# A change to a kernel

A Trainium2 kernel in raw Bass. Each change is traced through the code before it is run; then its result is given, and at the end why.

## The inputs

From the reference program:

~~~python
kernel_name = 'mk_prb_d1_jaxref_r4_01e920'
_drawn_inputs = setup_inputs
def setup_inputs(seed: int=0):
    np.random.seed(seed)
    _w = jnp.asarray
    def _L0_attn_setup():
        import jax, jax.numpy as jnp
        import numpy as np
        B, N, C = (2, 512, 256)
        H = 16
        D = C // H
        key = jax.random.key(seed)
        ks = jax.random.split(key, 5)
        s = 0.02
        return {'x': jax.random.normal(ks[0], (B, N, C), dtype=jnp.float32), 'qkv_w': jax.random.normal(ks[1], (C, 3 * C), dtype=jnp.float32) * s, 'qkv_b': jax.random.normal(ks[2], (3 * C,), dtype=jnp.float32) * s, 'proj_w': jax.random.normal(ks[3], (C, C), dtype=jnp.float32) * s, 'proj_b': jax.random.normal(ks[4], (C,), dtype=jnp.float32) * s}
    _L0_attn_in = _L0_attn_setup()
    def _L0_ffn_setup():
        import jax, jax.numpy as jnp
        import numpy as np
        DIM = 256
        HIDDEN = 768
        SCALE = 1.0 / 127.0
        def _dequant(w_int, dtype):
            return w_int.astype(dtype) * jnp.asarray(SCALE, dtype)
        key = jax.random.key(seed)
        k_x, k_g, k_u, k_d = jax.random.split(key, 4)
        x = jax.random.normal(k_x, (4, 512, DIM), dtype=jnp.float32)
        w_gate = jax.random.randint(k_g, (HIDDEN, DIM), -127, 128, dtype=jnp.int32)
        w_up = jax.random.randint(k_u, (HIDDEN, DIM), -127, 128, dtype=jnp.int32)
        w_down = jax.random.randint(k_d, (DIM, HIDDEN), -127, 128, dtype=jnp.int32)
        return {'x': x, 'w_gate': w_gate, 'w_up': w_up, 'w_down': w_down}
    _L0_ffn_in = _L0_ffn_setup()
    _d = {'L0_attn_x': _L0_attn_in['x'], 'L0_attn_qkv_w': _L0_attn_in['qkv_w'], 'L0_attn_qkv_b': _L0_attn_in['qkv_b'], 'L0_attn_proj_w': _L0_attn_in['proj_w'], 'L0_attn_proj_b': _L0_attn_in['proj_b'], 'L0_ffn_w_gate': _L0_ffn_in['w_gate'], 'L0_ffn_w_up': _L0_ffn_in['w_up'], 'L0_ffn_w_down': _L0_ffn_in['w_down']}
    _x0 = _d['L0_attn_x']
    _d['L0_attn_x'] = jax.random.normal(jax.random.fold_in(jax.random.key(seed), 1), (8, 512, 256), dtype=_x0.dtype)
    del _x0
    return _d
def setup_inputs(seed=0):
    import zlib
    import numpy as np
    out = dict(_drawn_inputs(seed))
    spreads = {}
    factors = {'L0_attn_qkv_w': 64.0,
     'L0_attn_qkv_b': 64.0,
     'L0_attn_proj_w': 64.0,
     'L0_attn_proj_b': 64.0}
    for name, (base, spread) in spreads.items():
        noise = np.random.default_rng([zlib.crc32(name.encode()), seed]).standard_normal(out[name].shape)
        drawn = base * np.exp(spread * noise) if base else spread * noise
        out[name] = jnp.asarray(drawn.astype(out[name].dtype))
    for name, factor in factors.items():
        out[name] = (out[name] * factor).astype(out[name].dtype)
    return out
~~~

## The kernel

This version passes the check below. Parts that the changes do not touch are left out, as marked.

~~~python
from contextlib import ExitStack
import concourse.bass as bass
from concourse import mybir
F32 = mybir.dt.float32
F32R = mybir.dt.float32r
I32 = mybir.dt.int32
ALU = mybir.AluOpType
ACT = mybir.ActivationFunctionType
AX_X = mybir.AxisListType.X
P = 128
ROWS = 8
TOK = 512
NT = TOK // P
C = 256
KC = C // P
HEADS = 16
HD = C // HEADS
HG = 4
NG = HEADS // HG
PAIRS = HEADS // 2
HID = 768
KH = HID // P
STEPS = NG * NT
LEAD = 6
SCALE = float(HD) ** -0.5
QUANT = 1.0 / 127.0
EPS = 1e-5
HALF = 64
STACK = 3 * HD
WITH_MAX = STACK + 2
CHUNK_BANKS = 3
WARM_UP = 8
SPREADS = 4
STACK_LOADS = 4
HIGH_AT = (0, 1)
HIGHS_IN_DRAM = (slice(0, 3, 2), slice(1, 3))
LOW_IN_DRAM = (1, 0)
BUSY_AFTER_LAST = 6
STEADY = [
    (0, 0, "up", 4, 0, (2,)), (0, 0, "gate", 4, 0, (0,)),
    (1, 0, "v", 1, 0, (1, 2)),
    (2, 0, "up", 5, 0, (1,)), (2, 0, "gate", 5, 0, (0,)), (2, 0, "max", 1, 0, (2,)),
    (3, 0, "proj", 0, -1, (2, 1)),
    (4, 0, "q", 0, 1, (0, 2)),
    (5, 0, "k", 0, 1, (1, 0)),
    (6, 0, "proj", 1, -1, (2, 1)), (6, 0, "max", 2, 0, (0,)),
    (7, 0, "q", 1, 1, (2, 0)),
    (8, 0, "k", 1, 1, (1, 2)),
    (9, 0, "down", 0, 0, (0, 1)),
    (10, 0, "down", 1, 0, (1, 2)), (10, 0, "max", 3, 0, (0,)),
    (11, 0, "up", 0, 1, (1,)), (11, 0, "gate", 0, 1, (0,)),
    (12, 0, "up", 1, 1, (2,)), (12, 0, "gate", 1, 1, (1,)),
    (13, 0, "up", 2, 1, (0,)), (13, 0, "gate", 2, 1, (2,)),
    (14, 0, "up", 3, 1, (1,)), (14, 0, "gate", 3, 1, (0,)), (14, 0, "max", 0, 1, (2,)),
    (15, 0, "v", 0, 1, (2, 1)),
]
ENDS = {"up": (0, 1)}
TWELFTHS = 12
TOGETHER = {("up", i): ("gate", i) for i in range(KH)}
IN_PARTS = tuple((kind, i) for kind in ("v", "q", "k", "proj") for i in range(2))
WPREP = ("wgate", "wup", "wdown")
FIRST_IN_ORDER = [
    (0, 0, "xn", 0, 1), (0, 0, "xn", 1, 1), (1, 0, "q", 0, 1), (1, 2, "k", 0, 1),
# ... lines 64 to 72 stand in the diff
    (15, 1, "v", 0, 1), (15, 2, "up", 3, 1),
]
FIRST = [c + ((n % CHUNK_BANKS,),) for n, c in enumerate(FIRST_IN_ORDER)]
def any_chunk(like, kind, i):
    return True
def is_max(like, kind, i):
    return kind == "max"
def in_parts(like, kind, i):
    return like >= 0 and (kind, i) in IN_PARTS
def freed_by_act(like, kind, i):
    return kind in ("v", "up") or like >= 0 and kind in ("q", "k", "proj")
def freed_by_dve(like, kind, i):
    return in_parts(like, kind, i) or kind != "max" and not freed_by_act(like, kind, i)
def first_on_act(like, kind, i):
    return kind == "gate" or like == -1 and kind in ("xn", "q", "k") + WPREP
SPLITS = (("xn", 0), ("xn", 1), ("q", 0), ("k", 0), ("q", 1), ("k", 1))
WHOLE_AT = {item: n % 2 for n, item in enumerate(SPLITS)}
SQUARES_AFTER = (("k", 1), ("up", 0), ("wdown", 2))
DECISION_AFTER = ("v", 0)
STATS_AT = ((8, 1), (9, 1), (9, 2), (10, 1))
AVERAGE_AT = (10, 2)
RESID_AT = ((8, 0), (9, 0))
ROW1_STATS_AT = ((4, 2), (5, 1), (5, 2), (6, 1))
ROW1_AVERAGE_AT = (13, 2)
PROJ_LOW_AT = (12, 0)
TURN_AT = ((13, 1), (14, 1))
ROW1_TURN_AT = ((0, 1), (0, 2))
TOKENS_SPLIT_AT = ((2, 1), (3, 1))
HIGH_DELAY = 5
FIRST_HIGH_DELAY = 2
SLOTS = 3
LEAVE, INVERT, DIVIDE, RETURN, HIGH, LOW = 1, 2, 2, 4, 5, 5
class Row:
    def __init__(self, at, like):
        self.at, self.like = at, like
    def has(self, offset):
        return 0 <= self.like + offset < ROWS
def chunks_of(like):
    if like < 0:
        return FIRST
    return [c for c in STEADY if 0 <= like + c[4] < ROWS and not (like == ROWS and c[2] == "proj")]
def rows_of(engine, step):
    step(Row(-1, -1))
    step(Row(0, 0))
    with engine.Fori(1, ROWS - 2) as b:
        step(Row(b, 1))
    step(Row(ROWS - 2, ROWS - 2))
    step(Row(ROWS - 1, ROWS - 1))
    step(Row(ROWS, ROWS))
def count(row, which, chunk=None, kind=None, index=None):
    like = row.like
    mine = chunks_of(like)
    if chunk is None:
        (chunk,) = [c for c in mine if c[2:4] == (kind, index)]
    total = sum(which(r, *c[2:4]) for r in range(-1, like) for c in chunks_of(r))
    total += sum(which(like, *c[2:4]) for c in mine[:mine.index(chunk) + 1])
    return total + sum(which(0, *c[2:4]) for c in STEADY) * (row.at - like)
def chunk_named(like, kind, index):
    (chunk,) = [c for c in chunks_of(like) if c[2:4] == (kind, index)]
# ... lines 132 to 138 left out
def halved_up_to(row, chunk):
    before = sum(len(halved_of(r)) for r in range(row.like)) + halved_of(row.like).index(chunk) + 1
    return before + len(halved_of(1)) * (row.at - row.like)
def users_before(row, chunk):
    users = []
    for bank in chunk[5]:
        mine = chunks_of(row.like)
        for back in range(row.like + 2):
            r = Row(row.at - back, row.like - back)
            found = [c for c in (chunks_of(r.like) if back else mine[:mine.index(chunk)]) if bank in c[5]]
# ... lines 149 to 152 left out
def build(nc, x, qkv_w, qkv_b, proj_w, proj_b, w_gate, w_up, w_down, out):
# ... lines 154 to 156 left out
    q_spread = nc.dram_tensor("q_spread", [C, 3, TOK], F32, kind="Internal").ap()
    x_turned = nc.dram_tensor("x_turned", [C, TOK], F32, kind="Internal").ap()
    k_spread = nc.dram_tensor("k_spread", [C, 3, TOK], F32, kind="Internal").ap()
    with ExitStack() as ctx:
# ... lines 161 to 164 left out
        def sem(name):
            return ctx.enter_context(nc.semaphore(name))
# ... lines 167 to 176 left out
        xn = sb("xn", [P, NT, C])
# ... lines 178 to 180 left out
        moments = sb("moments", [P, NT, 2])
        rstd = sb("rstd", [P, NT])
        minus_half = sb("minus_half", [P, NT])
        eps = sb("eps", [P, NT])
        xn_t = [sb(f"xn_t{i}", [P, KC, TOK], F32R) for i in "hl"]
        qk_parts = [sb(f"qk_parts{i}", [P, 2, 2, TOK], F32R) for i in range(KC)]
        ot_parts = sb("ot_parts", [P, KC, 2, TOK], F32R)
        q_stack = sb("q_stack", [P, PAIRS, TOK], F32R)
        k_stack = sb("k_stack", [P, PAIRS, TOK], F32R)
        v_ones = sb("v_ones", [P, NT, HEADS, 2 * HD])
        probs = sb("probs", [P, 2, HG, TOK])
        neg_max = sb("neg_max", [P, 2, 2, 2 * NT])
        max_t = [sb(f"max_t{i}", [HG * NT, P], F32R) for i in "hl"]
        low_squares = sb("low_squares", [P, 3])
        all_exact = sb("all_exact", [1, 1], I32)
        o_blocks = sb("o_blocks", [P, TOK // 32, 2 * HD])
        inv_sum = sb("inv_sum", [P, TOK // 32])
        o_norm = sb("o_norm", [P, TOK // 32, 2, HD])
        ot = sb("ot", [P, TOK])
        v_part = sb("v_part", [P, TOK])
        p_part = sb("p_part", [P, KC, TOK])
        gated = sb("gated", [P, 2, TOK])
        hid = sb("hid", [P, 2, TOK])
        hid_t = [sb(f"hid_t{i}", [P, KH, TOK], F32R) for i in "hl"]
        resid = sb("resid", [P, NT, C])
        raw = probs[:, :, :, :].rearrange("p a h n -> p (a h n)")
        raw_qkv = raw[:, 0:KC * 3 * C].rearrange("p (k n) -> p k n", k=KC)
        raw_p = raw[:, KC * 3 * C:KC * 4 * C].rearrange("p (k n) -> p k n", k=KC)
        raw_g = raw[:, KC * 4 * C:KC * 4 * C + KH * C]
        raw_u = v_ones[:, :, :, :].rearrange("p a h n -> p (a h n)")[:, 0:KH * C]
        raw_d = sb("raw_d", [P, KH * C])[:, :]
        whole = raw_d[:, 0:2 * TOK].rearrange("p (a n) -> p a n", a=2)
        w_last = raw_d[:, 2 * TOK:2 * TOK + C]
        st_bank = ps("st_bank", [P, 2, TOK])
        s_bank = ps("s_bank", [P, 2, TOK])
        o_bank = ps("o_bank", [P, TOK])
        dense = ps("dense", [P, CHUNK_BANKS, TOK])
        w_in = [sem(f"w_in_{n}") for n in ("qkv", "p", "g", "u", "d")]
        qk_bias_in = sem("qk_bias_in")
        v_bias_in = sem("v_bias_in")
        v_bias_wide = sem("v_bias_wide")
        v_bias_projected = sem("v_bias_projected")
        p_bias_ready = sem("p_bias_ready")
        bias_in = sem("bias_in")
        x0_in = [sem(f"x0_in{i}") for i in range(2)]
        x_in = sem("x_in")
        resid_in = [sem(f"resid_in{i}") for i in range(2)]
        spread = [sem(f"spread{i}") for i in range(KC)]
        stack_in = [sem(f"stack_in{g}") for g in range(NG)]
        max_in = [sem(f"max_in{g}") for g in range(NG)]
        out_done = [sem(f"out_done{i}") for i in range(2)]
        ident_zero = sem("ident_zero")
        ident_ready = sem("ident_ready")
        const_pool = sem("const_pool")
        ones_ready = sem("ones_ready")
        v_ones_ready = sem("v_ones_ready")
        w_high = sem("w_high")
        w_low = sem("w_low")
        w_float = sem("w_float")
        w_down_float = sem("w_down_float")
        w_p_low = sem("w_p_low")
        squares_done = sem("squares_done")
        squares_sum = sem("squares_sum")
        exact_known = sem("exact_known")
        st_done = sem("st_done")
        exp_done = sem("exp_done")
        s_done = sem("s_done")
        max_done = sem("max_done")
        pv_done = sem("pv_done")
        o_left = sem("o_left")
        inv_done = sem("inv_done")
        even_divided = sem("even_divided")
        odd_divided = sem("odd_divided")
        ot_done = sem("ot_done")
        ot_high = sem("ot_high")
        ot_low0 = sem("ot_low0")
        ot_low1 = sem("ot_low1")
        last_left = sem("last_left")
        last_inv = sem("last_inv")
        last_divided = sem("last_divided")
        last_ot = sem("last_ot")
        w_last_in = sem("w_last_in")
        last_projected = sem("last_projected")
        last_added = sem("last_added")
        dense_done = sem("dense_done")
        act_done = sem("act_done")
        act_free = sem("act_free")
        dve_free = sem("dve_free")
        split_high = sem("split_high")
        split_low = sem("split_low")
        max_high = sem("max_high")
        max_low = sem("max_low")
        hid_product = sem("hid_product")
        hid_high = sem("hid_high")
        hid_low = sem("hid_low")
        half_made = sem("half_made")
        stats_done = sem("stats_done")
        moments_done = sem("moments_done")
# ... lines 279 to 287 left out
        def left_at(row, step, slot, delay, groups=range(NG)):
# ... lines 289 to 291 left out
            for g in groups:
                for back in (0, 1):
                    r = Row(row.at - back, row.like - back)
                    if r.has(0) and SLOTS * (NT * (g + 1) - STEPS * back) == at:
# ... lines 296 to 304 left out
        def wait_freed(engine, row, chunk, bank=None):
            if chunk[2] == "max":
                engine.wait_ge(max_low, count(row, is_max, chunk))
            elif freed_by_act(row.like, *chunk[2:4]) and (not in_parts(row.like, *chunk[2:4]) or bank == chunk[5][0]):
                engine.wait_ge(act_free, count(row, freed_by_act, chunk))
            else:
                engine.wait_ge(dve_free, count(row, freed_by_dve, chunk))
# ... lines 312 to 315 left out
        def splits_at(row, step, slot):
            if row.like == -1:
                return []
            items = [("xn", n) for n in range(KC) if (step, slot) == TOKENS_SPLIT_AT[n] and row.has(0) and row.has(1)]
            if slot == 1:
                items += [c[2:4] for c in chunks_at(row, step - 1, 0) if c[2:4] in SPLITS]
            return [(item, len(SPLITS) * row.at + SPLITS.index(item)) for item in items]
        def gates_at(row, step, slot):
            if row.like == -1:
                return [c for c in chunks_at(row, step, slot) if c[2] == "gate"]
            return [c for c in chunks_at(row, step, 0) if c[2] == "gate" and slot == 2]
        def ups_first(row, step, slot):
            ups = [c[3] for c in chunks_at(row, step, slot) if c[2] == "up"]
            return [c for c in chunks_of(row.like) if c[2] == "gate" and c[3] in ups]
        def hidden_at(row, step, slot):
            found = []
            for back in (1, 0):
                r = Row(row.at - back, row.like - back)
                if -1 <= r.like <= ROWS:
                    before = SLOTS * (STEPS * back + step) + slot - (FIRST_HIGH_DELAY if r.like < 0 else HIGH_DELAY)
                    found += [(r, c) for c in chunks_of(r.like) if c[2] == "up" and SLOTS * c[0] + c[1] == before]
            return found
        def number(row, kind, index):
            return count(row, lambda like, k, i: k == kind, kind=kind, index=index)
# ... lines 340 to 353 left out
        def measured_at(row, step, slot):
            if row.like == -1 and (step, slot) in ROW1_STATS_AT:
                return ROW1_STATS_AT.index((step, slot)), 1
            if row.has(0) and row.has(2) and (step, slot) in STATS_AT:
                return STATS_AT.index((step, slot)), row.at + 2
            return None
        def turned_at(row, step, slot):
            if row.like == 0 and (step, slot) in ROW1_TURN_AT:
                return ROW1_TURN_AT.index((step, slot)), 1
            if row.has(0) and row.has(2) and (step, slot) in TURN_AT:
                return TURN_AT.index((step, slot)), row.at + 2
            return None
        def averaged_at(row, step, slot):
            if row.like == -1 and (step, slot) == ROW1_AVERAGE_AT:
                return 1
            if row.has(0) and row.has(2) and (step, slot) == AVERAGE_AT:
                return row.at + 2
            return None
        def weight_place(kind, i):
            w = {"wgate": w_g, "wup": w_u, "wdown": w_d}[kind]
            if kind == "wdown":
                return w, (slice(None), slice(2 * i, 2 * i + 2), slice(None))
            return w, (slice(None), slice(None), slice(C * i, C * (i + 1)))
        @block.sync
        def _(sp):
            def load_x(at):
                for q in range(NT):
                    sp.dma_start(xn[32 * q:32 * (q + 1), :, :], x_blocks[at, q]).then_inc(x_in, 16)
            def turn(at):
                sp.wait_ge(turn_done, KC * at)
                places = x_turned.rearrange("(b r) (q n) -> q r b n", r=32, q=NT)
                for q in range(NT):
                    sp.dma_start(places[q], xn[32 * q:32 * (q + 1), :, :].rearrange("p t c -> p (t c)").rearrange(
                        "p (b n) -> p b n", n=P)).then_inc(turned_out, 16)
                sp.wait_ge(turned_out, 16 * NT * at)
                sp.dma_start(xn_wide, x_turned.rearrange("(k p) n -> p k n", p=P)).then_inc(turned_in, 16)
            def raw_weight(n, dst, src):
                sp.dma_start(dst, src).then_inc(w_in[n], 16)
            def spread_heads(row, kind, i):
                to, which = (q_spread, 0) if kind == "q" else (k_spread, 1)
                mine = to[P * i:P * (i + 1)]
                if row.like == -1:
                    sp.wait_ge(act_done, count(row, first_on_act, kind=kind, index=i))
                else:
                    sp.wait_ge(split_high, len(SPLITS) * row.at + SPLITS.index((kind, i)) + 1)
                high = qk_parts[i][:, which, HIGH_AT[which], :].bitcast(F32)
                sp.dma_start(mine[:, HIGHS_IN_DRAM[which]],
                             high.unsqueeze(1).broadcast_to([P, 2, TOK])).then_inc(spread[i], 16)
                if row.like == -1:
                    sp.wait_ge(dve_free, count(row, freed_by_dve, kind=kind, index=i))
                else:
                    sp.wait_ge(split_low, len(SPLITS) * row.at + SPLITS.index((kind, i)) + 1)
                sp.dma_start(mine[:, LOW_IN_DRAM[which]],
                             qk_parts[i][:, which, 1 - HIGH_AT[which], :].bitcast(F32)).then_inc(spread[i], 16)
            def load_later_weights():
                raw_weight(4, raw_d.bitcast(I32).rearrange("p (k n) -> p k n", n=HID),
                           w_down.rearrange("(k p) n -> p k n", p=P))
                raw_weight(1, raw_p, proj_w.rearrange("(k p) n -> p k n", p=P))
                sp.dma_start(v_bias[:, :], qkv_b[2 * C:3 * C].rearrange("(k p) -> p k", p=P),
                             allow_slow_non_contiguous=True).then_inc(v_bias_in, 16)
                sp.dma_start(p_bias[:, :], proj_b.partition_broadcast(P)).then_inc(bias_in, 16)
            def heads_spread(row, i):
                if row.like >= 0:
# ... lines 417 to 425 stand in the diff
                        both = parts[P * (g // 2):P * (g // 2 + 1)].rearrange("(p r e d) a n -> r e (d a) p n", p=2, r=2,
                                                                             e=2)[:, g % 2]
# ... lines 428 to 433 stand in the diff
                for part in range(2):
                    at = STACK + part
                    sp.dma_start(q_stack[at:at + HALF + 1:HALF, 2 * g:2 * g + 2].bitcast(F32),
                                 max_t[part][:, :].bitcast(F32)).then_inc(max_in[g], 16)
            def store(row, half):
                tiles = slice(half * NT // 2, (half + 1) * NT // 2)
                sp.wait_ge(bias_in, 16)
                sp.wait_ge(projected, KC * (row.at - 1) + half + 1)
                sp.dma_start(out_rows[row.at - 1, :, tiles], resid[:, tiles, :]).then_inc(out_done[half], 16)
            def load_resid(row, half):
                tiles = slice(half * NT // 2, (half + 1) * NT // 2)
                if row.has(-1):
                    sp.wait_ge(bias_in, 16)
                    sp.wait_ge(out_done[half], 16 * row.at)
                sp.dma_start(resid[:, tiles, :], x_rows[row.at, :, tiles]).then_inc(resid_in[half], 16)
            def step(row):
                if row.like == -1:
                    for half in range(2):
                        tiles = slice(half * NT // 2, (half + 1) * NT // 2)
                        sp.dma_start(xn[:, tiles, :], x_rows[0, :, tiles]).then_inc(x0_in[half], 16)
                    sp.dma_start(qk_bias[:, :], qkv_b[0:2 * C].rearrange("(k p) -> p k", p=P),
                                 allow_slow_non_contiguous=True).then_inc(qk_bias_in, 16)
                    raw_weight(0, raw_qkv, qkv_w.rearrange("(k p) n -> p k n", p=P))
                    raw_weight(2, raw_g.bitcast(I32).rearrange("p (k n) -> p k n", n=C),
                               w_gate.rearrange("(k p) n -> p k n", p=P))
                    raw_weight(3, raw_u.bitcast(I32).rearrange("p (k n) -> p k n", n=C),
                               w_up.rearrange("(k p) n -> p k n", p=P))
# ... lines 461 to 470 stand in the diff
                if row.has(0):
                    load_max(row, 1)
                if row.has(0) and row.has(-1):
                    store(row, 0)
                if row.has(1):
                    spread_heads(row, "q", 0)
                if row.has(0):
# ... lines 478 to 489 stand in the diff
                if row.has(0):
                    load_resid(row, 1)
                if row.has(1):
                    spread_heads(row, "q", 1)
                if row.has(1):
                    spread_heads(row, "k", 1)
                    load_stack(row, 1)
                if row.has(1):
                    heads_spread(row, 1)
                if row.has(0):
                    load_max(row, 3)
                if row.like == -1:
                    load_stack(row, 2)
                    load_stack(row, 3)
                    load_max(row, 0)
                elif row.has(1):
                    load_stack(row, 2)
                    load_max(row, 0)
                    if row.has(2):
                        turn(row.at + 2)
                    load_stack(row, 3)
                if row.like == ROWS:
                    for tiles in (slice(0, 2), slice(2, 3), slice(3, 4)):
                        sp.wait_ge(last_added, tiles.stop)
                        sp.dma_start(out_rows[row.at - 1, :, tiles],
                                     resid[:, tiles, :]).then_inc(out_done[tiles.start // 2], 16)
                    sp.wait_ge(out_done[0], 16 * ROWS)
                    sp.wait_ge(out_done[1], 16 * (ROWS + 1))
            rows_of(sp, step)
        @block.gpsimd
        def _(pool):
            nc.gpsimd.memset(ident[:, :], 0.0).then_inc(ident_zero, 1)
            pool.wait_ge(ident_zero, 1)
            nc.gpsimd.affine_select(out=ident[:, :], in_=ident[:, :], compare_op=ALU.not_equal, fill=1.0, base=0,
                                    pattern=[[-1, P]], channel_multiplier=1).then_inc(ident_ready, 1)
            nc.gpsimd.memset(minus_half[:, :], -0.5)
            nc.gpsimd.memset(eps[:, :], EPS).then_inc(const_pool, 1)
            nc.gpsimd.memset(k_stack[:, :, :].bitcast(F32), 1.0).then_inc(ones_ready, 1)
            pool.wait_ge(const_pool, 1)
            def deviation(number):
                pool.wait_ge(moments_done, NT * (number + 1))
                nc.gpsimd.tensor_tensor(rstd[:, :], moments[:, :, 1], eps[:, :], ALU.add).then_inc(var_done, 1)
                pool.wait_ge(var_done, number + 1)
                nc.gpsimd.tensor_tensor(rstd[:, :], rstd[:, :], minus_half[:, :], ALU.pow).then_inc(rstd_done, 1)
            def normalise(row, number):
                pool.wait_ge(const_pool, 1)
                pool.wait_ge(rstd_done, number + 1)
                if row.like >= 0:
                    pool.wait_ge(split_low, len(SPLITS) * row.at + SPLITS.index(("xn", 1)) + 1)
                for t in range(NT):
                    nc.gpsimd.tensor_scalar(xn_blocks[:, :, t, :], xn[:, t, :].rearrange("p (b r) -> p b r", r=32), moments[:, t, 0:1], rstd[:, t:t + 1],
                                            ALU.subtract, ALU.mult).then_inc(xn_done, 1)
            def hidden_product(row, chunk):
                m = chunk[3]
                (up,) = [c for c in chunks_of(row.like) if c[2:4] == ("up", m)]
                wait_freed(pool, row, up)
# ... lines 546 to 548 left out
            def hidden_low(row, chunk):
                m = chunk[3]
                pool.wait_ge(hid_high, number(row, "up", m))
                nc.gpsimd.tensor_tensor(hid_t[1][:, m, :], gated[:, m % 2, :], hid_t[0][:, m, :].bitcast(F32),
                                        ALU.subtract).then_inc(hid_low, 1)
            def split_into_low(item, n):
                kind, i = item
                pool.wait_ge(split_high, n + 1)
                if kind == "xn":
                    both, high, low = xn_wide[:, i, :], xn_t[0][:, i, :], xn_t[1][:, i, :]
                else:
                    both = whole[:, WHOLE_AT[kind, i], :]
                    which = 0 if kind == "q" else 1
                    high, low = (qk_parts[i][:, which, at, :] for at in (HIGH_AT[which], 1 - HIGH_AT[which]))
                nc.gpsimd.tensor_tensor(low, both, high.bitcast(F32), ALU.subtract).then_inc(split_low, 1)
# ... lines 564 to 570 left out
            def add_projection(row, chunk):
                i = chunk[3]
                pool.wait_ge(act_free, count(row, freed_by_act, chunk))
                pool.wait_ge(dve_free, count(row, freed_by_dve, chunk))
                both = resid[:, 2 * i:2 * i + 2, :]
                nc.gpsimd.tensor_tensor(both, p_part[:, i, :].rearrange("p (t c) -> p t c", t=2), both, ALU.add
# ... lines 577 to 582 left out
            def step(row):
                if row.like == -1:
                    deviation(0)
                    pool.wait_ge(dense_done, count(row, any_chunk, kind="wup", index=2))
                    nc.gpsimd.memset(v_ones[:, :, :, :], 1.0).then_inc(v_ones_ready, 1)
                for s in range(STEPS):
                    for slot in range(SLOTS):
# ... lines 590 to 596 left out
                        if row.has(0) and (s, slot) in RESID_AT:
                            half = RESID_AT.index((s, slot))
# ... lines 599 to 614 left out
                        for chunk in gates_at(row, s, slot) if row.has(0) else ups_first(row, s, slot):
# ... lines 616 to 622 left out
        def _(act):
# ... lines 624 to 635 left out
            def take(row, chunk):
                _, _, kind, i, offset, _ = chunk
                bank = halves(dense[:, chunk[5][0], :]) if in_parts(row.like, kind, i) else bank_of(chunk)
                act.wait_ge(dense_done, count(row, any_chunk, chunk))
                if kind in ("q", "k") and row.has(0):
                    n = len(SPLITS) * row.at + SPLITS.index((kind, i))
# ... lines 642 to 645 left out
                elif kind == "xn":
                    nc.scalar.activation(halves(xn_t[0][:, i, :]), bank, ACT.Copy).then_inc(act_done, 1)
                elif kind in ("q", "k"):
# ... lines 649 to 652 left out
                elif kind == "v":
                    if row.has(0):
                        if row.like > 0 or i == 0:
                            act.wait_ge(dve_free, count(Row(row.at - 1 + (i == 0), row.like - 1 + (i == 0)), freed_by_dve,
                                                        kind="v", index=1 - i))
# ... lines 658 to 663 left out
                elif kind == "proj":
# ... lines 665 to 667 left out
                elif kind == "max":
                    places = dense[0:HG * NT, chunk[5][0], 0:P]
                    if count(Row(row.like, row.like), is_max, chunk) > 1:
                        act.wait_ge(max_in[(i - 1) % NG], 32 * (row.at + (1 if i else 0) + offset))
                    nc.scalar.activation(max_t[0][:, :], places, ACT.Copy).then_inc(max_high, 1)
                elif kind == "gate":
# ... lines 674 to 677 left out
                elif kind == "up":
# ... lines 679 to 685 left out
            def split_into_high(row, item, n):
                kind, i = item
                if kind == "xn":
                    act.wait_ge(turned_in, 16 * (row.at + 1))
                    act.wait_ge(dense_done, count(row, any_chunk, kind="gate", index=KH - 1))
                    both, high = xn_wide[:, i, :], xn_t[0][:, i, :]
                else:
                    wait_freed(act, row, chunk_named(row.like, kind, i))
                    both = whole[:, WHOLE_AT[kind, i], :]
# ... lines 695 to 697 left out
                nc.scalar.activation(high, both, ACT.Copy).then_inc(split_high, 1)
            def square_lows(n):
                kind, w = (("wgate", w_g), ("wup", w_u), ("wdown", w_d))[n]
                act.wait_ge(dve_free, count(Row(-1, -1), freed_by_dve, kind=kind, index=2))
# ... lines 702 to 708 left out
            def attention_high(row, g):
                i = g // 2
                act.wait_ge(ot_done, 2 * row.at + i + 1)
                if row.has(-1):
                    act.wait_ge(dense_done, count(row, any_chunk, kind="proj", index=1))
                nc.scalar.activation(ot_parts[:, i, 0, :], ot[:, :], ACT.Copy).then_inc(ot_high, 1)
            def hidden_high(row, chunk):
                m = chunk[3]
                act.wait_ge(hid_product, number(row, "up", m))
                nc.scalar.activation(hid_t[0][:, m, :], gated[:, m % 2, :], ACT.Copy).then_inc(hid_high, 1)
            def step(row):
                if row.like == -1:
                    split_high_of_weights(0, w_qkv[0][:, :, 0:C], raw_qkv[:, :, 0:C])
                for s in range(STEPS):
                    for slot in range(SLOTS):
                        if row.has(0) and slot in (0, 2):
# ... lines 725 to 729 left out
                        for chunk in sorted(chunks_at(row, s, slot), key=lambda c: row.has(0) and c[2] != "max"):
                            if chunk[2] not in ("gate", "down"):
                                take(row, chunk)
                            if row.like == -1 and chunk[2] == "gate":
                                take(row, chunk)
                            if row.like == -1 and chunk[2:4] == ("xn", 1):
                                split_high_of_weights(0, w_qkv[0][:, :, C:3 * C], raw_qkv[:, :, C:3 * C])
                            if row.like == -1 and chunk[2:4] == ("gate", 1):
# ... lines 738 to 740 left out
                            if row.like == -1 and chunk[2:4] in SQUARES_AFTER:
                                square_lows(SQUARES_AFTER.index(chunk[2:4]))
                        if row.has(0):
# ... lines 744 to 749 left out
        def _(dve):
            def statistics(t):
                nc.vector.bn_stats(stats[:, t, :], xn[:, t, :]).then_inc(stats_done, 1)
            def statistics_done(number):
                dve.wait_ge(stats_done, NT * (number + 1))
            def turn_blocks(half, number):
                dve.wait_ge(xn_done, NT * (number + 1))
                n = C // 64
                nc.vector.transpose(xn[:, 2 * half:2 * half + 2, :].rearrange("p t c -> p (t c)"),
                                    xn_blocks[:, n * half:n * (half + 1), :, :].rearrange("p b t r -> p (b t r)")
                                    ).then_inc(turn_done, 1)
            def normalise_first():
                dve.wait_ge(rstd_done, 1)
                for t in range(NT):
                    nc.vector.tensor_scalar(xn[:, t, :], xn[:, t, :], moments[:, t, 0:1], rstd[:, t:t + 1],
# ... lines 765 to 768 left out
            def maxima(row, s, half):
                g, pair, qt, n, ahead = pair_ahead(row, s, half)
                dve.wait_ge(s_done, n + 1)
                nc.vector.tensor_reduce(neg_max[:, g % 2, :, NT * pair + qt], score_bank(row, half)[:, :, :], AX_X,
                                        ALU.max, negate=True).then_inc(max_done, 1)
            def take(row, chunk):
                _, _, kind, i, offset, _ = chunk
                bank = bank_of(chunk)
                if first_on_act(row.like, kind, i):
                    dve.wait_ge(act_done, count(row, first_on_act, chunk))
                else:
                    dve.wait_ge(dense_done, count(row, any_chunk, chunk))
                if kind == "xn":
                    nc.vector.tensor_tensor(halves(xn_t[1][:, i, :]), bank, halves(xn_t[0][:, i, :].bitcast(F32)),
                                            ALU.subtract).then_inc(dve_free, 1)
                elif kind in ("q", "k"):
# ... lines 785 to 790 left out
                elif kind == "gate":
                    part = halves(gated[:, i % 2, :])
                    nc.vector.scalar_tensor_tensor(part, part, 1.0, bank, ALU.add, ALU.mult).then_inc(dve_free, 1)
                elif kind == "down":
                    dve.wait_ge(resid_ready, NT * row.at + 2 * i + 2)
                    both = resid[:, 2 * i:2 * i + 2, :]
                    nc.vector.tensor_tensor(both, bank, both, ALU.add).then_inc(dve_free, 1)
# ... lines 798 to 801 left out
            def split_maxima(row, chunk):
                dve.wait_ge(max_high, count(row, is_max, chunk))
                nc.vector.tensor_tensor(max_t[1][:, :], dense[0:HG * NT, chunk[5][0], 0:P], max_t[0][:, :].bitcast(F32),
                                        ALU.subtract).then_inc(max_low, 1)
            def add_part(row, chunk):
                _, _, kind, i, _, _ = chunk
                part = dense[:, chunk[5][1], :]
                if kind == "proj":
                    dve.wait_ge(dense_done, count(row, any_chunk, chunk))
                    dve.wait_ge(dve_free, count(of_row(row, -1), freed_by_dve, kind="down", index=i))
                    both = resid[:, 2 * i:2 * i + 2, :]
                    nc.vector.tensor_tensor(both, part.rearrange("p (t c) -> p t c", t=2), both, ALU.add
                                            ).then_inc(dve_free, 1)
                    return
                dve.wait_ge(act_free, count(row, freed_by_act, chunk))
# ... lines 817 to 832 left out
            def both_return(row, g):
# ... lines 834 to 838 left out
                elif row.like > 0:
                    dve.wait_ge(ot_low1, row.at)
                nc.vector.transpose(ot[:, :], o_norm[:, :, :, :].rearrange("p b a d -> p (b a d)")).then_inc(ot_done, 1)
            def last_group():
# ... lines 843 to 860 left out
                dve.wait_ge(dve_free, count(Row(ROWS - 1, ROWS - 1), freed_by_dve, kind="down", index=1))
# ... lines 862 to 880 left out
            def prepare(after):
                if after == ("xn", 1):
# ... lines 883 to 885 left out
                elif after == ("k", 0):
                    to_float(3, raw_u)
                elif after == ("wdown", 2):
# ... lines 889 to 891 left out
                elif after == DECISION_AFTER:
# ... lines 893 to 919 left out
                                split_maxima(row, chunk)
                        for chunk in chunks_at(row, s, 0) if slot == 2 else ():
                            if in_parts(row.like, *chunk[2:4]):
                                add_part(row, chunk)
                        if measured and measured[0] == 0:
                            dve.wait_ge(x_in, 16 * NT * measured[1])
                        if measured:
                            statistics(measured[0])
                        if averaged is not None:
                            average()
                        if turned_at(row, s, slot):
                            turn_blocks(*turned_at(row, s, slot))
                        attention_out(row, s, slot)
                        if row.like == -1:
                            for chunk in chunks_at(row, s, slot):
                                if freed_by_dve(-1, *chunk[2:4]):
                                    take(row, chunk)
                                prepare(chunk[2:4])
                        else:
                            for chunk in gates_at(row, s, slot):
                                take(row, chunk)
            rows_of(dve, step)
        @block.tensor
        def _(pe):
            SPLIT = ((0, 0), (1, 0), (0, 1))
            STATIONARY_EXACT = ((0, 0), (0, 1))
            MOVING_EXACT = ((0, 0), (1, 0))
            def scores_t(row, s, half):
                g, kt = s // NT, s % NT
                n = 2 * (STEPS * row.at + s) + half
                pair = 2 * g + half
                if kt == 0 and half == 0:
                    pe.wait_ge(max_in[g], 32 * (row.at + 1))
                if after_scores(row, s - 1):
                    pe.wait_ge(exp_done, n - 1)
                elif after_scores(row, s) and half == 1:
                    pe.wait_ge(max_done, 2 * STEPS * ROWS)
                elif STEPS * row.like + s > 0 or half > 0:
                    pe.wait_ge(exp_done, n)
                else:
                    pe.wait_ge(max_done, 2 * LEAD)
                for r in range(2):
                    rows = slice(HALF * r, HALF * r + WITH_MAX)
                    done = nc.tensor.matmul(transposed_bank(row, s, half)[:, r, :],
                                            k_stack[rows, pair, P * kt:P * (kt + 1)], q_stack[rows, pair, :],
                                            start=True, stop=True, tile_position=(HALF * r, 0))
                done.then_inc(st_done, 1)
# ... lines 967 to 974 stand in the diff
                    pe.wait_ge(max_done, n - 1)
                for r in range(2):
                    rows = slice(HALF * r, HALF * r + STACK)
                    done = nc.tensor.matmul(score_bank(row, half)[:, r, :], q_stack[rows, pair, P * qt:P * (qt + 1)],
                                            k_stack[rows, pair, :], start=True, stop=True, tile_position=(HALF * r, 0))
                done.then_inc(s_done, 1)
            def probs_v(row, s):
                g, kt = (s - 1) % STEPS // NT, (s - 1) % NT
                n = STEPS * row.at + s
                pe.wait_ge(exp_done, 2 * n)
                if s == 1:
                    wait_freed(pe, of_row(row, -1), chunk_named(row.like - 1, "v", 0))
                if s == 1 + NT // 2:
                    wait_freed(pe, row, chunk_named(row.like, "v", 1))
                if kt == 0 and STEPS * row.like + s > 1:
                    pe.wait_ge(o_left, NG * row.at + s // NT)
                for j in range(HG):
                    done = nc.tensor.matmul(o_bank[32 * j:32 * (j + 1), :], v_ones[:, kt, 8 * (g // 2) + 2 * j + g % 2, :],
                                            probs[:, (s - 1) % 2, j, :], start=kt == 0, stop=kt == NT - 1,
                                            tile_position=(0, 32 * j))
                done.then_inc(pv_done, 1)
            def product(bank, stationary, moving, tiles, parts=SPLIT, moving_low=None):
                for n, (a, b) in enumerate(parts):
                    if b == 1 and moving_low is not None:
                        pe.wait_ge(dve_free, moving_low)
                    for k in range(tiles):
                        done = nc.tensor.matmul(bank, stationary(a, k), moving(b, k), start=n == 0 and k == 0,
                                                stop=n == len(parts) - 1 and k == tiles - 1)
                return done
            def terms_in(spec):
                return len(spec[3])
            def half_product(spec, swap, some=slice(None)):
                banks, stationary, moving, terms = spec
                for n, (a, b, k) in list(enumerate(terms))[some]:
                    for r in range(2):
                        h = (r + swap) % 2
                        rows = slice(HALF * r, HALF * (r + 1))
                        done = nc.tensor.matmul(banks[h], stationary(h, a, k)[rows], moving(h, b, k)[rows],
                                                start=swap == 0 and n == 0, stop=swap == 1 and n == len(terms) - 1,
                                                tile_position=(HALF * r, 0))
                return done
            def product_in_parts(row, chunk, part):
                _, _, kind, i, _, _ = chunk
                if kind == "v":
                    terms = [(h, a, b, k) for h in range(2) for a, b in SPLIT for k in range(KC)]
                elif kind == "proj":
                    terms = [(h, a, b, k) for h in range(2) for k in range(KC) for a, b in ((0, 0), (0, 1), (1, 0))]
# ... lines 1022 to 1027 left out
                for at in range(cut) if part == 0 else [cut + part - 1 if kind in ("v", "proj") else cut]:
# ... lines 1029 to 1039 left out
                    for r in range(2):
                        rows = slice(HALF * r, HALF * (r + 1))
# ... lines 1042 to 1050 left out
                        done = nc.tensor.matmul(bank, stationary, moving, start=terms[at] == of_each[h][0],
                                                stop=terms[at] == of_each[h][-1] and (kind in ("v", "proj") or part == 2),
                                                tile_position=(HALF * r, 0))
# ... lines 1054 to 1056 left out
            def terms_of(parts, tiles):
                return [(a, b, k) for a, b in parts for k in range(tiles)]
# ... lines 1059 to 1063 left out
            def chunk_before(row, chunk, exact):
                _, _, kind, i, offset, _ = chunk
                bank = dense[:, chunk[5][0], :]
                if kind == "xn":
# ... lines 1068 to 1070 left out
                if kind in ("q", "k"):
                    if kind == "q" and i == 0:
                        pe.wait_ge(act_done, count(row, first_on_act, kind="xn", index=1))
# ... lines 1074 to 1076 left out
                    low = count(row, freed_by_dve, kind="xn", index=1) if kind == "q" and i == 0 else None
# ... lines 1078 to 1084 left out
                if kind in ("gate", "up"):
                    w = w_g if kind == "gate" else w_u
                    if kind == "gate" and i == 0:
                        pe.wait_ge(dve_free, count(row, freed_by_dve, kind="wup", index=2))
# ... lines 1089 to 1103 left out
            def transposed_rows(bank, i):
                for t in range(NT):
                    done = nc.tensor.transpose(bank[:, tile(t)], xn[:, t, tile(i)], ident[:, :])
                return done
            def chunk_products(row, chunk, exact):
# ... lines 1109 to 1116 left out
                done.then_inc(dense_done, 1)
            def made_together(row, chunk):
                return [chunk] + [c for c in chunks_of(row.like) if c[2:4] == TOGETHER.get(chunk[2:4])]
            def spec_of(row, chunk, exact):
# ... lines 1121 to 1126 left out
                if kind == "up":
# ... lines 1128 to 1141 left out
            def end_product(row, chunk, exact, part):
                if in_parts(row.like, *chunk[2:4]):
                    if part > 0:
                        done = product_in_parts(row, chunk, part)
                    if part == 2:
                        done.then_inc(dense_done, 1)
# ... lines 1148 to 1150 left out
                ahead, behind = (0, of_all) if long_product(chunk) else ENDS[chunk[2]]
                some = (slice(0, ahead), slice(ahead, of_all - behind), slice(of_all - behind, of_all))[part]
# ... lines 1153 to 1157 left out
                if some.stop == of_all:
                    done.then_inc(dense_done, len(made_together(row, chunk)))
# ... lines 1160 to 1192 left out
            def chunks(row, s, slot, exact):
                for chunk in chunks_at(row, s, slot):
                    if row.like == -1 or chunk[2] == "max":
                        chunk_products(row, chunk, exact)
                    if row.like == -1 and chunk[2:4] == ("xn", 1):
# ... lines 1198 to 1207 left out
            def step(row, exact):
                for s in range(STEPS):
# ... lines 1210 to 1216 left out
                    if row.has(0):
# ... lines 1218 to 1224 left out
                    if row.has(0):
# ... lines 1226 to 1236 left out
                    if row.has(0) and not after_scores(row, s):
                        scores_t(row, s, 1)
                    ahead = product_at(row, s + 1)
                    if pair_ahead(row, s, 1):
                        scores(row, s, 1)
                    if ahead:
                        begin_product(row, ahead, exact)
# ... lines 1244 to 1279 left out
~~~

## The check

Each version is built for the chip and then run in the instruction-level simulator with its race detector on. The run must end, and the outputs must be finite and agree with the reference within bounds. A version can fail by a data race, a semaphore race, a deadlock, NaN or inf, wrong values, a read of memory that it has not written, or a refusal by the build. The simulator fills memory that was never written with NaN and refuses most reads of bytes that still belong to an earlier tile.

## Change 1, to the kernel above

~~~diff
--- before.py
+++ after.py
@@ -64,9 +64,8 @@
     (2, 0, "wgate", 0, 1), (2, 0, "wgate", 1, 1), (2, 0, "wgate", 2, 1),
     (3, 0, "wup", 0, 1), (3, 0, "wup", 1, 1), (3, 0, "wup", 2, 1),
     (4, 0, "q", 1, 1), (5, 0, "k", 1, 1),
-    (7, 0, "gate", 0, 1), (8, 0, "up", 0, 1),
-    (10, 2, "gate", 1, 1),
-    (11, 2, "up", 1, 1),
+    (10, 1, "gate", 0, 1), (10, 2, "up", 0, 1),
+    (11, 1, "gate", 1, 1), (11, 2, "up", 1, 1),
     (12, 1, "wdown", 0, 1), (12, 1, "wdown", 1, 1), (12, 2, "gate", 2, 1),
     (13, 1, "wdown", 2, 1), (13, 2, "up", 2, 1),
     (14, 1, "max", 0, 1), (14, 2, "gate", 3, 1),
@@ -417,9 +416,7 @@
                     sp.wait_ge(bias_in, 16)
                 sp.wait_ge(spread[i], 16 * SPREADS * (row.at + 2))
             def load_stack(row, g):
-                if row.like == -1:
-                    sp.wait_ge(ones_ready, 1)
-                else:
+                if row.like >= 0:
                     sp.wait_ge(st_done, 2 * STEPS * row.at + 2 * NT * (g + 1))
                 for half in range(2):
                     for stack, parts in ((q_stack, q_spread), (k_stack, k_spread)):
@@ -428,6 +425,15 @@
                         first = HALF * half
                         sp.dma_start(stack[first:first + STACK, 2 * g:2 * g + 2].bitcast(F32),
                                      both[half]).then_inc(stack_in[g], 16)
+            def load_first_stack():
+                sp.wait_ge(ones_ready, 1)
+                for pair in range(2):
+                    for stack, parts in ((q_stack, q_spread), (k_stack, k_spread)):
+                        both = parts[0:P].rearrange("(p r e d) a n -> r e (d a) p n", p=2, r=2, e=2)[:, 0]
+                        for half in range(2):
+                            first = HALF * half
+                            sp.dma_start(stack[first:first + STACK, pair].bitcast(F32),
+                                         both[half][:, pair]).then_inc(stack_in[0], 16)
             def load_max(row, g):
                 sp.wait_ge(bias_in, 16)
                 sp.wait_ge(max_low, count(row, is_max, kind="max", index=g))
@@ -461,10 +467,7 @@
                 if row.like == 0:
                     sp.wait_ge(dense_done, count(Row(-1, -1), any_chunk, kind="wdown", index=2))
                     sp.dma_start(w_last, proj_w[P:2 * P]).then_inc(w_last_in, 16)
-                if row.like == -1:
-                    sp.wait_ge(dense_done, count(row, any_chunk, kind="xn", index=1))
-                    load_x(1)
-                elif row.has(2):
+                if row.has(0) and row.has(2):
                     if row.like == 0:
                         turn(1)
                     load_x(row.at + 2)
@@ -478,12 +481,18 @@
                     load_resid(row, 0)
                 if row.has(1):
                     spread_heads(row, "k", 0)
+                if row.like == -1:
+                    sp.wait_ge(dense_done, count(row, any_chunk, kind="xn", index=1))
+                    load_x(1)
                 if row.has(0):
                     load_max(row, 2)
                 if row.has(0) and row.has(-1):
                     store(row, 1)
                 if row.has(1):
                     heads_spread(row, 0)
+                if row.like == -1:
+                    load_first_stack()
+                elif row.has(1):
                     load_stack(row, 0)
                 if row.like == -1:
                     load_later_weights()
@@ -967,8 +976,11 @@
             def scores(row, s, half):
                 g, p, qt, n, ahead = pair_ahead(row, s, half)
                 pair = 2 * g + p
-                if p == 0 and qt == 0:
-                    pe.wait_ge(stack_in[g], 16 * STACK_LOADS * (row.at + ahead + 1))
+                if g == 0 and row.like == -1:
+                    if qt == 0:
+                        pe.wait_ge(stack_in[0], 16 * STACK_LOADS * (p + 1))
+                elif p == 0 and qt == 0:
+                    pe.wait_ge(stack_in[g], 16 * STACK_LOADS * (row.at + ahead + 1 + (g == 0)))
                 if row.like >= 0:
                     pe.wait_ge(max_done, n)
                 elif STEPS * row.like + s + LEAD > 0:
~~~

### Trace

1. The hunks in order:
- `FIRST_IN_ORDER`: gate 0, up 0 and gate 1 move in time, to (10,1), (10,2) and (11,1). `up 1` stays at (11,2). Touches the dense banks, `gated`, `hid` and their counts.
- `load_stack`: the `ones_ready` wait goes. `row.like >= 0` keeps the `st_done` wait.
- `load_first_stack` is new: DMAs into `q_stack` and `k_stack`, pairs 0 and 1, all on `stack_in[0]`.
- `load_x(1)` in row -1 moves behind `spread_heads(row, "k", 0)`. The other branch is now `row.has(0) and row.has(2)`.
- Row -1 calls `load_first_stack()` instead of `load_stack(row, 0)`; other rows keep `load_stack`.
- `scores`: new waits on `stack_in[0]`.

2. Chunk order. `FIRST` gives banks by `n % CHUNK_BANKS`. Before: xn 0,1; q0 2; k0 3; wgate 4-6; wup 7-9; q1 10; k1 11; gate0 12; up0 13; gate1 14; up1 15. After: the same sequence, so banks 0,1,2,0 for gate0, up0, gate1, up1 stand, and every `count` by list position stands too. Only the step at which each engine handles them changes.

3. Does hidden work for up 0 still precede reuse of `gated[:, 0]`? Up 0 is at slot 3*10+2 = 32; with `FIRST_HIGH_DELAY` 2 its high comes at 34, which is (11,1). Gate 2 is at (12,2), slot 38. The next user of that half comes later. Up 1 at slot 35 has its high at 37, (12,1), unchanged. ACT at (11,1) waits `hid_product`, which needs up 0 from (10,2). No circle there. `square_lows(1)` now follows up 0 at (10,2), still before `DECISION_AFTER` at (15,1). Its body is left out.

4. Moved `load_x(1)`. DVE row -1 statistics start at (4,2) and wait for `x_in` 64. SP now passes first the waits for q0 and k0: `act_done` and `dve_free` of k 0. The k 0 chunk stands at (1,2), which DVE takes before (4,2). So SP does not need anything DVE does after its `x_in` wait. The writer of `xn` still waits for `dense_done` of xn 1, after the PE transposes read it. In row 0 the new condition is true as before; at rows 7 and 8 false as before. No hang comes from this move.

5. Is `ones_ready` still ahead of the other loads? `load_stack(row, 1)`, 2 and 3 in row -1 come on SP after `load_first_stack`, whose first line is `sp.wait_ge(ones_ready, 1)`. SP blocks there, so the memset of `k_stack` is finished before each later issue.

6. Shapes. `parts[0:P]` rearranged gives r, e, (d a), p, n = 2, 2, 48, 2, 512. `[:, 0]` picks e, `both[half]` is [48,2,512], `[:, pair]` is [48,512]. The destination `stack[first:first+48, pair]` is [48,512]. For g=0 pairs 0 and 1 are the same bytes as `2*g:2*g+2`. Legal, and `heads_spread(row, 0)` has already waited for `spread[0]` at 64.

7. Totals on `stack_in[0]`. First load: 2 pairs x 2 stacks x 2 halves = 8 DMAs, 128. Each of rows 0 to 6 adds 4 x 16 = 64. Row 0 looking ahead to row 1 waits 64*(0+1+1+1) = 192 = 128+64. Row 6 waits 64*(6+1+1+1) = 576 = 128+7*64. Group 1 in row -1 takes the `elif`: 64*(-1+1+1) = 64, its four loads. The final counts agree, so no wait is out of reach.

8. Now the partial count. In row -1, g=0: p=0, qt=0 waits `stack_in[0]` at 64; p=1 waits at 128. SP issues all eight DMAs after `ones_ready` with no wait between them. The intended 64 is pair 0's four DMAs. Can pair 1's increments contribute? The Trainium skill's DMA page says each DMA posts its 16 in parts from engines that finish independently, that completion is not FIFO per issuing engine, and that two DMAs in flight on one semaphore let a wait pass before the earlier has landed. These have 48 partitions, so k is up to 16, spread over engines. For example pair 0 could give 60 and pair 1's early engines 4: the wait of 64 passes while part of `k_stack[64:112, 0]` is still in flight.

9. Does another wait close it? Before that score matmul in row -1, `STEPS * row.like + s + LEAD > 0` concerns `max_done`; at the first step it is not even positive. `st_done` and `max_in[0]` come later. Nothing printed tells PE that pair 0's own four are complete. PE then reads `q_stack[rows, 0, ...]` and `k_stack[rows, 0, :]` at risk. Elsewhere each printed wait on a DMA semaphore asks for the full total issued so far: `x_in` 64 per row, `spread` 64 per row, `max_in` 32, and `x0_in`, `resid_in`, `out_done` are split by half. So this is the one partial wait.

10. Weighing. The certain structural fault is step 8: a wait at 64 that different increments out of 128 can meet. The same hole leaves PE's read of pair 0 unordered with the DMA write, a data race, but the ambiguous semaphore value is the root and should be named first. Deadlock, shapes and counts closed. The forecast is a semaphore race on `stack_in[0]`; the remaining doubt is whether the checker treats DMAs of one queue as finishing in order.

Verdict before the run: it fails with a semaphore race (chance of passing: 14 in 100).

### Result

The version failed with a semaphore race.

~~~text
SemaphoreRace: PE (I-2853) waits for semaphore $118 stack_in0 >= 64, which can be met by SP (I-73) (incremented it to 16), SP (I-74) (incremented it to 32), SP (I-75) (incremented it to 48), SP (I-76) (incremented it to 64) and also by SP (I-77) (incremented it to 80), SP (I-78) (incremented it to 96), SP (I-79) (incremented it to 112), SP (I-80) (incremented it to 128): on hardware the wait may pass after either.
~~~

## Trying a fix

Step 8 found this fault. PE's `stack_in0 >= 64` can be met by pair 0's DMAs (I-73 to I-76, 16 to 64) or with help from pair 1's (I-77 to I-80, 80 to 128), since `load_first_stack` puts both on `stack_in[0]`. Pair 1 needs its own semaphore.

~~~diff
--- before.py
+++ after.py
@@ -227,4 +227,5 @@
         spread = [sem(f"spread{i}") for i in range(KC)]
         stack_in = [sem(f"stack_in{g}") for g in range(NG)]
+        first_pair1_in = sem("first_pair1_in")
         max_in = [sem(f"max_in{g}") for g in range(NG)]
         out_done = [sem(f"out_done{i}") for i in range(2)]
@@ -434,5 +435,5 @@
                             first = HALF * half
                             sp.dma_start(stack[first:first + STACK, pair].bitcast(F32),
-                                         both[half][:, pair]).then_inc(stack_in[0], 16)
+                                         both[half][:, pair]).then_inc((stack_in[0], first_pair1_in)[pair], 16)
             def load_max(row, g):
                 sp.wait_ge(bias_in, 16)
@@ -977,9 +978,8 @@
                 g, p, qt, n, ahead = pair_ahead(row, s, half)
                 pair = 2 * g + p
-                if g == 0 and row.like == -1:
-                    if qt == 0:
-                        pe.wait_ge(stack_in[0], 16 * STACK_LOADS * (p + 1))
-                elif p == 0 and qt == 0:
-                    pe.wait_ge(stack_in[g], 16 * STACK_LOADS * (row.at + ahead + 1 + (g == 0)))
+                if p == 0 and qt == 0:
+                    pe.wait_ge(stack_in[g], 16 * STACK_LOADS * (row.at + ahead + 1))
+                elif g == 0 and row.like == -1 and qt == 0:
+                    pe.wait_ge(first_pair1_in, 16 * STACK_LOADS)
                 if row.like >= 0:
                     pe.wait_ge(max_done, n)
~~~

Pair 0's four DMAs alone bring `stack_in[0]` to 64, and pair 1's bring `first_pair1_in` to 64. Row 0 then adds 64, so its look-ahead wait falls from 192 to 128 and row 6's from 576 to 512. Later loads stay behind `st_done`, which follows both PE waits. The new risks are one more semaphore and a fault in left-out lines that the race hid, such as in the moved gate and up chunks. A pass is likely. Chance of passing: 84 in 100.

The patched version passed the check.

The pass confirms that separate semaphores for the two pairs cure the fault. It runs in the simulator and was not run on a chip. Nothing of the change is given up: pair 0's score matmul can still start before pair 1's data has landed, at the price of one semaphore. The printed code shows no other such wait to mend. The order in which `scores` takes the two pairs comes from `pair_ahead`, whose body is left out, so what the try says of both PE waits rests partly on lines not printed. The moved chunks and `load_x(1)` passed only together with this patch, so neither is proven alone.

## Why change 1 failed

An increment that a wait does not count is safe if it is ordered after the wait or after the counted increments. Pair 1's have neither order: by the Trainium skill's DMA page, completion is not FIFO per issuing engine. A chip could read stale or still-filling parts of both stacks; which bytes would be wrong was not tested. Before the change, PE waited for the whole total of `load_stack(row, 0)` before either pair.

The trace in hindsight. Step 8 decided it, and step 9 rightly found no printed wait of PE that closes it. Recounted: 192 and 576 in step 7 hold for the failing version, as do the banks 0, 1, 2, 0 in step 2 and slots 32, 34 and 38 in step 3. Step 3 rests partly on left-out bodies (`hidden_product`, `square_lows`). The result settles the doubt of step 10 for this wait: the checker does not take the increments of these DMAs of one queue on one semaphore as landing in order. The patched version keeps the new chunk steps and the moved `load_x(1)`, so these pass in the simulator.

To carry over. When a batch of DMAs on one semaphore is cut so that a consumer may start after the first part, check whether its wait asks for less than the total that can be issued by then. If it does, give each part its own semaphore, or order the later part's increments after the wait or after the increments that the wait counts.
